# A change to a kernel

A Trainium2 kernel in raw Bass. Each change is traced through the code before it is run; then its result is given, and at the end why.

## The inputs

From the reference program:

~~~python
kernel_name = 'mk_gnn_resnorm_d1_gnn_r16_6e1e0a'
~~~

The reference program's inputs, by name, type and shape:

~~~text
x: float32 [3125, 128]
src: int32 [103125]
dst: int32 [103125]
L0_gnn_Wq1: float32 [128, 512]
L0_gnn_bq1: float32 [512]
L0_gnn_Wk1: float32 [128, 512]
L0_gnn_bk1: float32 [512]
L0_gnn_Wv1: float32 [128, 512]
L0_gnn_bv1: float32 [512]
L0_gnn_Ws1: float32 [128, 512]
L0_gnn_bs1: float32 [512]
L0_gnn_Wq2: float32 [512, 256]
L0_gnn_bq2: float32 [256]
L0_gnn_Wk2: float32 [512, 256]
L0_gnn_bk2: float32 [256]
L0_gnn_Wv2: float32 [512, 256]
L0_gnn_bv2: float32 [256]
L0_gnn_Ws2: float32 [512, 128]
L0_gnn_bs2: float32 [128]
~~~

## The kernel

This version passes the check below. Parts that the changes do not touch are left out, as marked.

~~~python
import math
from contextlib import ExitStack
import concourse.bass as bass
import concourse.mybir as mybir
F32 = mybir.dt.float32
F16 = mybir.dt.float16
BF16 = mybir.dt.bfloat16
I32 = mybir.dt.int32
ALU = mybir.AluOpType
ACT = mybir.ActivationFunctionType
AX = mybir.AxisListType
N = 3125
TP = 125
NT = N // TP
C = 128
H1, H2 = 4, 2
E = 103125
CE = 125
NCH = E // CE
CG = 11
CP = NCH // CG
# ... lines 22 to 29 left out
HALVES = ((0, 1), (2, 3))
ND = 4
NQ = len(CUTS) - ND
EXP_PARTS = ((0, 1), (2, 3), (4, 5, 6))
LEAD = 5
NORM_GROUPS = ((0, 12), (12, 23), (23, NT))
STORES_AT = {(14, 0): ((0, 6),), (14, 1): ((6, 12),), (24, 1): ((12, 18),), (NT, 0): ((18, 23), (23, NT))}
NORMS_AT = {(13, h, k): (6 * h + k - 1,) for h in range(2) for k in range(1, 7)}
NORMS_AT.update({(24, h, k): tuple(range(12 + 6 * h + k - 1, min(23, 12 + 6 * h + k))) for h in range(2) for k in range(1, 7)})
ROW_SPLIT = ((0, 112), (112, TP))
WD = 6
CB = 150
CA = -(-N // CB)
ROWS = WD * CA
WB = 6
KW = 2
PAIR = 2
BIG = 1.5 * 2.0 ** 23
NBAT = -(-N // (WD * WB))
WG = 5
NWP = WG * C
SLOTS = KW * C
# ... lines 52 to 59 stand in the diff
SOON = 4
LOG_SPLIT = ((0, 112), (112, ROWS))
SLOW = 3
MID = 1600.0
FAR = 300.0
STEEP = 2.0 ** 100
NO_COUNT = 2.0 ** -60
SCALE = float(C) ** -0.5
TINY = 1e-30
NO_EDGE = 1e28
P_UP = 2.0 ** 14
LOG_P_UP = math.log(P_UP)
V_UP = 2.0 ** 12
EXPONENT = 0x7F800000
INVERSE = 254 << 23
EPS_DENOM = 1e-16
EPS_NORM = 1e-5
def wait(eng, sem, value):
    if not (isinstance(value, int) and value <= 0):
        eng.wait_ge(sem, value)
def blocks_in(cut):
    return range(cut[0] // C, -(-cut[1] // C))
def width_of(b):
    return min(C, N - b * C)
def build(nc, x, src, dst, Wq1, bq1, Wk1, bk1, Wv1, bv1, Ws1, bs1,
          Wq2, bq2, Wk2, bk2, Wv2, bv2, Ws2, bs2, out):
    mask_dram = nc.dram_tensor("mask_scratch", (NBAT * WB * WD, CA * CB), F32, kind="Internal").ap()
    hT_dram = nc.dram_tensor("hT_scratch", (C, H1, N), F32, kind="Internal").ap()
    with ExitStack() as ctx:
        def sb(name, shape, dt=F32):
            return ctx.enter_context(nc.sbuf_tensor(name, shape, dt))
# ... lines 91 to 93 left out
        with ExitStack() as lay:
            def sb1(name, shape, dt=F32):
                return lay.enter_context(nc.sbuf_tensor(name, shape, dt))
# ... lines 97 to 111 left out
        with ExitStack() as lay:
            def sb2(name, shape, dt=F32):
                return lay.enter_context(nc.sbuf_tensor(name, shape, dt))
# ... lines 115 to 127 left out
class Scales:
    def __init__(self, nc, sb, sem, layer, H, KC, W, v_row, bias_cols, v_back, abs_w, up, bank, ident):
        self.nc, self.H, self.KC, self.W = nc, H, KC, W
        self.v_row, self.cols = v_row, bias_cols
        self.v_back, self.abs_w, self.bank, self.ident = v_back, abs_w, bank, ident
# ... lines 133 to 146 left out
    def bounds(self, pe):
        pe.wait_ge(self.s_abs, 6)
        pe.wait_ge(self.s_top, 1)
        for i in range(3):
            for k in range(self.KC):
                last = pe.matmul(self.bank[i][:, 0:self.H * C], self.top_b[:, k, :], self.abs_w[:, i, k, :],
                                 start=k == 0, stop=k == self.KC - 1)
            last.then_inc(self.s_bound, 1)
    def columns(self, pe):
        pe.wait_ge(self.s_up, 1)
        for i in range(2):
            for h in range(self.H):
                n = i * self.H + h
                last = pe.matmul(self.bank[4][:, n:n + 1], self.up[0:1, i, h * C:(h + 1) * C], self.ident[0:1, 0:1],
# ... lines 161 to 166 left out
    def power(self, dve, link, to, of):
        link(dve.tensor_scalar(to.bitcast(I32), of.bitcast(I32), EXPONENT, None, ALU.bitwise_and))
    def inverse(self, dve, link, to, of, sem=None):
        link(dve.tensor_scalar(to.bitcast(I32), of.bitcast(I32), -1, INVERSE, ALU.mult, ALU.add), sem)
# ... lines 171 to 174 left out
    def scale_bounds(self, dve, link):
        up, bound, H = self.up, self.abs_rows, self.H
        for i in range(3):
            dve.wait_ge(self.s_bound, i + 1)
            ins = dve.scalar_tensor_tensor(bound[:, i, :], self.bank[i][:, 0:H * C], TINY, bound[:, i, :], ALU.max, ALU.add)
        link(ins)
# ... lines 181 to 197 left out
    def scale_columns(self, dve, link):
        H = self.H
        dve.wait_ge(self.s_colp, 1)
        for i in range(2):
            b = self.cols[i]
            dve.tensor_tensor(b[:, :], b[:, :], self.bank[4][:, i * H:(i + 1) * H], ALU.mult).then_inc(self.s_scaled, 1)
# ... lines 204 to 210 left out
def mask_and_projections(nc, x, src, dst, Wk, bk, Wv, bv, Wq, bq, Ws, bs,
                         ident, L, mask_dram):
    xT, KT, V = L["featT"], L["KT"], L["V"]
    with ExitStack() as ctx:
        def sb(name, shape, dt=F32):
            return ctx.enter_context(nc.sbuf_tensor(name, shape, dt))
        def sem(name):
            return ctx.enter_context(nc.semaphore(name))
# ... lines 219 to 223 left out
        up_at = (H1 - 1) * N
        up = k_room[:, up_at:up_at + 3 * H1 * C].rearrange("c (i n) -> c i n", i=3)
        minus = sb("minus_ident", [C, C], F16)
        hot = sb("hot", [C, HOTS, PAIR * WB * KW * (ROWS + CB)], BF16)
        rel = sb("rel", [C, 2, NWP * KW, 2], F16)
        row_iota, col_iota = sb("row_iota", [C, ROWS], F16), sb("col_iota", [C, CB], F16)
        log = sb("log", [ROWS, LOGS, WB * CB])
        zeros = sb("zeros", [1, 512], BF16)
        pick = sb("pick", [96, C], BF16)
        bias_parts = sb("bias_parts", [96, H1 * C], BF16)
        bias_at = up_at + 3 * H1 * C
        bias_left = k_room[0:96, bias_at:bias_at + H1 * C]
        bias_high = [k_room[0:96, bias_at + (2 + i) * 256:bias_at + (3 + i) * 256].bitcast(BF16) for i in range(2, 4)]
        tiny = sb("tiny", [ROWS, 1])
        last_i, last = sb("last_i", [CP, CG], I32), sb("last", [CP, CG])
        first_dst = sb("first_dst", [CP, NWP], F16)
        ones, ones_f = sb("ones", [CP, 1], BF16), sb("ones_f", [C, 1])
        window_dst = sb("window_dst", [C, WG])
        chunk_f, skip = sb("chunk_f", [C, WG]), sb("skip_in_chunk", [C, WG])
        chunk_i, start_i = sb("chunk_i", [C, WG], I32), sb("start_i", [C, WG], I32)
        inside, many = sb("inside", [C, 1]), sb("many", [1, 1], I32)
        def late(t0, n, dt):
# ... lines 246 to 257 stand in the diff
        listed = rel[:, :, :, :].rearrange("e a n b -> e (a n b)").bitcast(F32)
        row_of, col_of = listed[0:CE, 0:NCH], listed[0:CE, NCH:2 * NCH]
        batch_iota = abs_w[0:CE, 0, 0, 0:WB * ROWS // 2].bitcast(F16)
        base = abs_w[0:CE, 1, 0, 0:NBAT]
        hot_flat = hot[0:CE, :, :].rearrange("e r n -> e (r n)")
        SH = WB * ROWS + CB
        slow_rows = [hot_flat[:, i * SH:i * SH + WB * ROWS] for i in range(2 * SLOW)]
        slow_cols = [hot_flat[:, i * SH + WB * ROWS:(i + 1) * SH] for i in range(2 * SLOW)]
        banks = ctx.enter_context(nc.psum_tensor("mask_banks", [C, 8, 512], F32))
        bank = [banks[:, i, :] for i in range(8)]
        s_last = sem("chunk_ends_loaded")
        s_x, s_wk, s_bias, s_late = (sem(n) for n in ("x_loaded", "weights_loaded", "bias_loaded", "late_loaded"))
        s_ident0, s_ident, s_minus, s_const = (sem(n) for n in ("ident_zeroed", "ident_ready", "minus_ready", "const_ready"))
        s_dve = sem("dve_chain")
        s_xtp, s_xt = sem("xT_in_psum"), sem("xT_ready")
        s_below, s_chunkp, s_chunk = sem("chunks_below_ready"), sem("chunks_counted"), sem("first_chunk_ready")
        s_probe = [sem(f"probe{n}_loaded") for n in range(WG)]
        s_start = sem("start_ready")
        s_got = [[sem(f"window_{end}{n}_loaded") for n in range(WG)] for end in ("dst", "src")]
        s_list, s_lp = sem("edge_values_ready"), sem("edge_values_in_psum")
        s_rel = [sem("row_values_ready"), sem("column_values_ready")]
        s_in, s_inp, s_many = sem("inside_ready"), sem("inside_in_psum"), sem("many_ready")
        s_hot, s_cnt, s_log = sem("hot_ready"), sem("count_in_psum"), sem("logarithm_ready")
        s_stored = [sem(f"mask_stored{i}") for i in range(LOGS)]
        s_pad = sem("value_pad_cleared")
        s_part, s_parts = sem("bias_part_chain"), sem("bias_parts_ready")
        s_up, s_hi = sem("unit_in_psum"), sem("unit_hi_ready")
        s_lowp, s_lo = sem("unit_low_in_psum"), sem("unit_low_ready")
        s_rows = sem("bias_rows_loaded")
        s_ends, s_ends_list, s_ep, s_e = (sem(n) for n in ("edge_lists_loaded", "edge_lists_converted", "ends_in_psum", "ends_ready"))
        s_ghot, s_gfree, s_gcnt, s_glog, s_gstored = (sem(n) for n in (
            "general_hot_ready", "general_hot_free", "general_count_in_psum", "general_log_free", "general_mask_stored"))
        scales = Scales(nc, sb, sem, 1, H1, 1, (Wk_sb, L["Wq"], Wv_sb), bv_sb,
                        (bk_sb, L["bq"]), L["v_back"], abs_w, up, [bank[5], bank[6], bank[7], None, bank[6]], ident)
        XG = 4
# ... lines 293 to 299 stand in the diff
        KU = H1 * NP
# ... lines 301 to 311 stand in the diff
        def col_hot(b, n):
            at = HALF + (b % PAIR * WB * KW + n) * CB
            return hot[:, b // PAIR % HOTS, at:at + CB]
        def counts(u):
            return banks[0:ROWS, BANKS_PER * u:BANKS_PER * (u + 1), 0:PER_BANK * CB]
        def window_counts(u, j, rows=C):
            return bank[BANKS_PER * u + j // PER_BANK][0:rows, j % PER_BANK * CB:(j % PER_BANK + 1) * CB]
        def unit_bank(m):
            return bank[5 + m % UNIT_BANKS]
        order = [("K", n) for n in range(KU - NT + 1)]
        for t in range(NT):
            order += [("V", t)] + ([("K", KU - NT + 1 + t)] if t < NT - 1 else [])
        LAST_AT = NBAT - 2
        unit_of = {KV_FROM + m * (LAST_AT - KV_FROM) // (UNITS - 1): m for m in range(UNITS)}
        def low_of(b):
            return next((m - 1 for c, m in unit_of.items() if c == b and m > 0), UNITS - 1 if b == LAST_AT + 1 else None)
        def unit_parts(m):
            kind, t = order[m]
            if kind == "K":
                h, (a, b) = t // NP, PIECES[t % NP]
                return [unit_bank(m)[:, 0:b - a]] + [KT[:, h, i, a:b] for i in range(2)]
            r = width_of(t)
            return ([unit_bank(m)[0:r, :].rearrange("p (h c) -> p h c", h=H1)] + [V[0:r, t, :, i, :] for i in range(2)])
        with nc.Block() as block:
            @block.sync
            def _(sp):
# ... lines 338 to 342 left out
                for ends in s_got:
                    sp.wait_ge(ends[0], 16)
                sp.dma_start(Wk_sb[:, 0, :], Wk).then_inc(s_wk, 16)
                sp.dma_start(L["Wq"][:, 0, :], Wq).then_inc(s_wk, 16)
                sp.dma_start(Wv_sb[:, 0, :], Wv).then_inc(s_wk, 16)
                for i, b in enumerate((bk, bq)):
                    sp.dma_start(scales.abs_rows[:, i, :], b.partition_broadcast(C)).then_inc(s_rows, 16)
                sp.dma_start(bv_sb[:, :], bv.partition_broadcast(C)).then_inc(s_rows, 16)
                with nc.allow_non_contiguous_dma("small bias columns"):
                    sp.dma_start(bk_sb[:, :], bk.rearrange("(h c) -> c h", c=C)).then_inc(s_bias, 16)
                    sp.dma_start(L["bq"][:, :], bq.rearrange("(h c) -> c h", c=C)).then_inc(s_bias, 16)
                sp.dma_start(L["bs"][:, :], bs.partition_broadcast(TP)).then_inc(s_late, 16)
                sp.dma_start(L["Ws"][:, 0, :], Ws).then_inc(s_late, 16)
                blocks = mask_dram.rearrange("(w j) (a b) -> (j a) w b", j=WD, b=CB)
                for b in range(NBAT):
                    sp.wait_ge(s_log, PAIRS + b + 1)
                    for r0, r1 in LOG_SPLIT:
                        sp.dma_start(blocks[r0:r1, WB * b:WB * (b + 1), :],
                                     log[r0:r1, b % LOGS, :].rearrange("p (w b) -> p w b", b=CB)
                                     ).then_inc(s_stored[b % LOGS], 16)
                for i in range(LOGS):
                    sp.wait_ge(s_stored[i], LOG_STORED * len(range(i, NBAT, LOGS)))
            @block.scalar
# ... lines 366 to 372 stand in the diff
                    act.activation(log[:, b % LOGS, :].rearrange("p (a b) -> p a b", a=BANKS_PER), counts(b % PAIRS), ACT.Ln,
                                   bias=tiny[:, 0:1], scale=math.e).then_inc(s_log, 1)
                def unit(m, part):
                    psum, *to = unit_parts(m)
# ... lines 377 to 383 stand in the diff
                            act.wait_ge(s_parts, 6)
                        ins = act.activation(to[part], psum, ACT.Identity, bias=bk_sb[:, h:h + 1])
                    else:
                        ins = act.copy(to[part], psum)
                    ins.then_inc((s_hi, s_lo)[part], 1)
                column_values(0)
                for n, g in enumerate(x_groups):
                    act.wait_ge(s_xtp, n + 1)
                    act.copy(xT[:, 0, g[0] * TP:(g[-1] + 1) * TP],
                             bank[EB[n % 2]][:, 0:len(g) * TP]).then_inc(s_xt, 1)
                act.wait_ge(s_wk, 48)
                act.wait_ge(s_rows, 48)
                scales.magnitudes(act)
                act.wait_ge(s_const, 5)
                for b in range(NBAT):
                    if b in LISTS_AT:
                        column_values(LISTS_AT.index(b) + 1)
                    if b == ROOT_AT:
                        scales.root(act)
                    if b == KV_FROM:
                        scales.wait_scaled(act)
                    logarithm(b)
# ... lines 406 to 410 left out
                act.wait_ge(s_many, 1)
                is_many = act.value_load(many[0:1, 0:1], min_val=0, max_val=1)
                with act.If(is_many > 0):
                    for i in range(LOGS):
                        act.wait_ge(s_stored[i], LOG_STORED * len(range(i, NBAT, LOGS)))
                    for which, ends in enumerate((dst, src)):
                        act.dma_start(ends_i[:, which, :], ends.rearrange("(p n) -> p n", p=CP)).then_inc(s_ends, 16)
# ... lines 418 to 432 left out
            def _(pool):
# ... lines 434 to 436 left out
                pool.iota(window_dst[:, :], [[WD * C, WG]], base=0, channel_multiplier=WD,
# ... lines 438 to 442 left out
                pool.memset(ones_f[:, :], 1.0).then_inc(s_const, 1)
# ... lines 444 to 452 left out
                def load_slots(n):
                    for which, ends in enumerate((dst, src)):
                        pool.indirect_dma_start(got[which][:, n * SLOTS:(n + 1) * SLOTS], None,
                                                ends.rearrange("(e one) -> e one", one=1),
                                                bass.IndirectOffsetOnAxis(ap=start_i[:, n:n + 1], axis=0)
                                                ).then_inc(s_got[which][n], 16)
                load_probe(0)
                pool.wait_ge(s_chunk, 2)
                load_probe(1)
                pool.wait_ge(s_start, 1)
                load_slots(0)
                for n in range(2, WG):
                    load_probe(n)
                pool.wait_ge(s_start, 2)
                for n in range(1, WG):
                    load_slots(n)
                pool.wait_ge(s_ident, 1)
                pool.tensor_scalar(minus[:, :], ident[:, :], -1.0, None, ALU.mult).then_inc(s_minus, 1)
                pool.wait_ge(scales.s_bound, 3)
                pool.iota(batch_iota, [[1, WB * ROWS]], base=0, channel_multiplier=0,
                          allow_small_or_imprecise_dtypes=True).then_inc(s_const, 1)
                pool.iota(base, [[-WB * ROWS, NBAT]], base=0, channel_multiplier=0,
                          allow_small_or_imprecise_dtypes=True).then_inc(s_const, 1)
                pool.memset(pick[:, :], 0.0).then_inc(s_part, 1)
# ... lines 477 to 482 stand in the diff
                pool.tensor_copy(bias_high[0], bias).then_inc(s_part, 1)
                pool.wait_ge(s_part, 2)
                pool.tensor_copy(bias_parts[0:32, :], bias_high[0][0:32, :]).then_inc(s_parts, 1)
                pool.tensor_tensor(bias_left, bias, bias_high[0], ALU.subtract).then_inc(s_part, 1)
                pool.wait_ge(s_part, 3)
                pool.tensor_copy(bias_high[1], bias_left).then_inc(s_part, 1)
                pool.wait_ge(s_part, 4)
                pool.tensor_copy(bias_parts[32:64, :], bias_high[1][32:64, :]).then_inc(s_parts, 1)
                pool.tensor_tensor(bias_parts[64:96, :], bias_left[64:96, :], bias_high[1][64:96, :], ALU.subtract).then_inc(s_parts, 1)
            @block.vector
            def _(dve):
                chain = [0]
                def link(ins, sem=None):
                    chain[0] += sem is None
                    ins.then_inc(sem or s_dve, 1)
                    dve.wait_ge(sem or s_dve, chain[0] if sem is None else 1)
                dve.memset(zeros[:, :], 0.0).then_inc(s_log, PAIRS)
                dve.memset(many[:, :], 0).then_inc(s_glog, PAIRS)
                dve.wait_ge(s_last, 16)
                link(dve.tensor_scalar(last[:, :], last_i[:, :], -MID, None, ALU.add))
                dve.wait_ge(s_const, 3)
                def chunks_below(w0, w1, g0, g1):
# ... lines 505 to 507 left out
                def first_chunks(w0, w1):
                    dve.wait_ge(s_chunkp, w1)
                    link(dve.tensor_scalar(chunk_f[:, w0:w1], chunks_psum(w0)[:, w0:w1], float(NCH - 1), None, ALU.min))
                    dve.tensor_copy(chunk_i[:, w0:w1], chunk_f[:, w0:w1]).then_inc(s_chunk, 1)
                chunks_below(0, 1, 0, CG)
                chunks_below(1, WG, 0, SOON)
                first_chunks(0, 1)
                chunks_below(1, WG, SOON, CG)
                first_chunks(1, WG)
                def first_slots(g0, g1):
                    for n in range(g0, g1):
                        dve.wait_ge(s_probe[n], 16)
                    G = g1 - g0
                    e0, e1 = g0 * CE, g1 * CE
                    link(dve.tensor_tensor(lower[:, e0:e1].rearrange("p (n e) -> p n e", n=G),
                                           probe[:, e0:e1].rearrange("p (n e) -> p n e", n=G),
                                           window_dst[:, g0:g1].unsqueeze(2).broadcast_to([C, G, CE]), ALU.is_lt))
                    link(dve.tensor_reduce(skip[:, g0:g1], lower[:, e0:e1].rearrange("p (n e) -> p n e", n=G), AX.X, ALU.add))
                    link(dve.scalar_tensor_tensor(skip[:, g0:g1], chunk_f[:, g0:g1], float(CE), skip[:, g0:g1], ALU.mult, ALU.add))
                    dve.tensor_scalar(start_i[:, g0:g1], skip[:, g0:g1], float(E - SLOTS), None, ALU.min).then_inc(s_start, 1)
                def slot_values(g0, g1):
                    for n in range(g0, g1):
                        for which in range(2):
                            dve.wait_ge(s_got[which][n], 16)
                    G = g1 - g0
                    a, b = g0 * SLOTS, g1 * SLOTS
                    link(dve.tensor_scalar(digit[:, a:b], got[1][:, a:b], 1.0 / CB, 0.5 / CB - 0.5, ALU.mult, ALU.add))
                    link(dve.tensor_scalar(digit[:, a:b], digit[:, a:b], BIG, BIG, ALU.add, ALU.subtract))
                    row3, dst3 = (v[:, a:b].rearrange("p (n e) -> p n e", n=G) for v in (row_v, got[0]))
                    link(dve.tensor_tensor(row3, dst3, window_dst[:, g0:g1].unsqueeze(2).broadcast_to([C, G, SLOTS]), ALU.subtract))
                    dve.scalar_tensor_tensor(row_v[:, a:b], row_v[:, a:b], float(CA), digit[:, a:b], ALU.mult, ALU.add).then_inc(s_list, 1)
# ... lines 539 to 545 stand in the diff
                        dve.wait_ge(s_rel[i], windows[-1] // C + 1)
                    wait(dve, s_cnt, PAIR * (d - HOTS + 1))
                    n = len(windows) * KW
                    for kind, (iota, width) in enumerate(((row_iota, ROWS), (col_iota, CB))):
                        values = rel[:, kind, windows[0] * KW:windows[0] * KW + n, :]
                        dve.tensor_tensor(
                            hot[:, d % HOTS, kind * HALF:kind * HALF + n * width].rearrange("e (n m two) -> e n m two", n=n, two=2),
                            iota[:, :].rearrange("e (m two) -> e m two", two=2).unsqueeze(1).broadcast_to([C, n, width // 2, 2]),
                            values.unsqueeze(2).broadcast_to([C, n, width // 2, 2]), ALU.is_equal).then_inc(s_hot, 1)
                first_slots(0, 1)
                slot_values(0, 1)
                row_values(0)
                dve.wait_ge(s_const, 7)
                for b in range(NBAT):
                    if b % PAIR == 0:
                        hots(b // PAIR)
                    if b == 0:
                        first_slots(1, WG)
# ... lines 564 to 571 stand in the diff
                        dve.wait_ge(s_bias, 32)
                        scales.scale_bounds(dve, link)
                    if b == ROOT_AT + 1:
                        scales.scale_weights(dve, link)
                    if b == ROOT_AT + 5:
                        scales.scale_columns(dve, link)
                    if b == CHECK_AFTER:
                        link(dve.tensor_scalar(valid, row_v, float(ROWS), None, ALU.is_lt))
                        link(dve.scalar_tensor_tensor(valid, row_v, 0.0, valid, ALU.is_ge, ALU.mult))
# ... lines 581 to 587 stand in the diff
                        if of == which:
                            dve.wait_ge(s_ep, n + 1)
                            to = (row_of, col_of)[which].rearrange("e (p g) -> e g p", g=CG)[:, g0:g1, :]
                            dve.tensor_copy(to, bank[EB[n % 2]][0:CE, 0:(g1 - g0) * CP].rearrange("e (g p) -> e g p", p=CP)
                                            ).then_inc(s_e, 1)
                dve.wait_ge(s_many, 1)
                is_many = dve.value_load(many[0:1, 0:1], min_val=0, max_val=1)
                with dve.If(is_many > 0):
                    dve.wait_ge(s_ends, 32)
                    dve.wait_ge(s_cnt, NBAT)
                    dve.wait_ge(s_const, CONSTS)
                    link(dve.tensor_scalar(high, ends_i[:, 1, :], 1.0 / CB, 0.5 / CB - 0.5, ALU.mult, ALU.add))
                    link(dve.tensor_scalar(high, high, BIG, BIG, ALU.add, ALU.subtract))
                    dve.scalar_tensor_tensor(ends_f[:, 0, :], ends_i[:, 0, :], float(CA), high, ALU.mult, ALU.add
                                             ).then_inc(s_ends_list, 1)
                    dve.scalar_tensor_tensor(ends_f[:, 1, :], high, -float(CB), ends_i[:, 1, :], ALU.mult, ALU.add
                                             ).then_inc(s_ends_list, 1)
                    for which in range(2):
                        ends_on_partitions(which)
                    dve.wait_ge(s_e, len(e_groups))
                    def general_hots(b, c, u):
                        for i in range(SLOW):
                            chunk = c * SLOW + i
                            dve.tensor_scalar(slow_rows[u * SLOW + i], batch_iota, row_of[:, bass.ds(chunk, 1)],
                                              base[:, bass.ds(b, 1)], ALU.subtract, ALU.is_equal)
                            ins = dve.tensor_scalar(slow_cols[u * SLOW + i], col_iota[0:CE, :], col_of[:, bass.ds(chunk, 1)],
                                                    None, ALU.is_equal)
                        ins.then_inc(s_ghot, 1)
                    with dve.Fori(0, NBAT) as b:
                        general_hots(b, 0, 0)
                        with dve.Fori(0, NCH // SLOW // 2) as c:
                            for u in range(2):
                                dve.wait_ge(s_gfree, b * (NCH // SLOW) + (2 * c + u + 1))
                                general_hots(b, 2 * c + u + 1, 1 - u)
                        dve.wait_ge(s_gfree, b * (NCH // SLOW) + NCH // SLOW)
            @block.tensor
            def _(pe):
                pe.wait_ge(s_const, 3)
                for n in range(WG):
                    pe.wait_ge(s_below, CG if n == 0 else 2 * CG)
                    for g in range(CG):
                        last_mm = pe.matmul(chunks_psum(n)[:, n:n + 1], below[:, g, n * C:(n + 1) * C], ones[:, :],
# ... lines 630 to 643 stand in the diff
                    wait(pe, s_lo, m - UNIT_BANKS + 1)
                    psum = unit_bank(m)
                    kind, t = order[m]
                    if kind == "K":
                        h, (a, b) = t // NP, PIECES[t % NP]
                        ins = pe.matmul(psum[:, 0:b - a], Wk_sb[:, 0, h * C:(h + 1) * C], xT[:, 0, a:b], start=True, stop=True,
                                        skip_group_check=True)
                    else:
                        r = width_of(t)
                        pe.wait_ge(s_parts, 6)
                        pe.matmul(psum[0:r, :], xT[:, 0, t * C:t * C + r], Wv_sb[:, 0, :], start=True, stop=False,
                                  skip_group_check=True)
                        ins = pe.matmul(psum[0:r, :], pick[:, 0:r], bias_parts[:, :], start=False, stop=True,
                                        skip_group_check=True)
                    ins.then_inc(s_up, 1)
                def unit_low(m):
                    psum, hi, _ = unit_parts(m)
                    pe.wait_ge(s_hi, m + 1)
                    kind, t = order[m]
                    r = C if kind == "K" else width_of(t)
                    pe.matmul(psum, minus[0:r, 0:r], hi, start=False, stop=True, skip_group_check=True).then_inc(s_lowp, 1)
                pe.wait_ge(s_ident, 1)
# ... lines 666 to 668 left out
                for n, g in enumerate(x_groups):
                    wait(pe, s_xt, n - 1)
                    for t in g:
                        last_mm = pe.transpose(bank[EB[n % 2]][:, (t - g[0]) * TP:(t - g[0] + 1) * TP],
                                               xres[:, t, :], ident[0:TP, 0:TP])
                    last_mm.then_inc(s_xtp, 1)
                for b in range(NBAT):
                    u = b % PAIRS
                    if b in LISTS_AT:
                        list_transposes(LISTS_AT.index(b) + 1)
                    pe.wait_ge(s_log, b + 1)
                    pe.wait_ge(s_hot, 2 * (b // PAIR) + 2)
                    for j in range(WB):
                        for k in range(KW):
                            ins = pe.matmul(window_counts(u, j), row_hot(b, j * KW + k), col_hot(b, j * KW + k),
                                            start=k == 0, stop=k == KW - 1, skip_group_check=True)
                    ins.then_inc(s_cnt, 1)
                    if b == BOUNDS_AT:
                        pe.wait_ge(s_xt, len(x_groups))
                        scales.bounds(pe)
                    if b == ROOT_AT + 2:
                        scales.columns(pe)
# ... lines 691 to 702 stand in the diff
                    if low_of(b) is not None:
                        unit_low(low_of(b))
                pe.wait_ge(s_many, 1)
                is_many = pe.value_load(many[0:1, 0:1], min_val=0, max_val=1)
                with pe.If(is_many > 0):
                    pe.wait_ge(s_log, NBAT + PAIRS)
                    pe.wait_ge(s_lo, UNITS)
                    for n, (which, g0, g1) in enumerate(e_groups):
                        pe.wait_ge(s_ends_list, 1 + which)
                        wait(pe, s_e, n - 1)
                        for g in range(g0, g1):
                            last_mm = pe.transpose(bank[EB[n % 2]][0:CE, (g - g0) * CP:(g - g0 + 1) * CP],
                                                   ends_f[:, which, g * CE:(g + 1) * CE], ident[0:CP, 0:CP])
                        last_mm.then_inc(s_ep, 1)
                    pe.wait_ge(s_e, len(e_groups))
                    def general_batch(b, u):
                        pe.wait_ge(s_glog, b + 1)
                        for j in range(BANKS_PER):
                            pe.matmul(counts(u)[:, j, :], zeros[:, 0:ROWS], zeros[:, 0:PER_BANK * CB], start=True, stop=False, skip_group_check=True)
                        CS = NCH // SLOW
                        def chunks(c, half):
                            pe.wait_ge(s_ghot, b * CS + (c + 1))
                            for i in range(SLOW):
                                for j in range(WB):
                                    ins = pe.matmul(window_counts(u, j, ROWS), slow_rows[half * SLOW + i][:, j * ROWS:(j + 1) * ROWS],
                                                    slow_cols[half * SLOW + i], start=False, stop=False, skip_group_check=True)
                            ins.then_inc(s_gfree, 1)
# ... lines 730 to 733 left out
                        for j in range(BANKS_PER):
                            ins = pe.matmul(counts(u)[:, j, 0:1], zeros[:, 0:ROWS], zeros[:, 0:1], start=False, stop=True,
                                            skip_group_check=True)
                        ins.then_inc(s_gcnt, 1)
# ... lines 738 to 742 left out
def projections2(nc, x, bs2, xres, Wk, bk, Wv, bv, Wq, bq, Ws, L, hT_dram, h_max, ident):
    hT, KT, V = L["featT"], L["KT"], L["V"]
    with ExitStack() as ctx:
        def sb(name, shape, dt=F32):
            return ctx.enter_context(nc.sbuf_tensor(name, shape, dt))
        def sem(name):
            return ctx.enter_context(nc.semaphore(name))
# ... lines 750 to 754 left out
        bank = [ctx.enter_context(nc.psum_tensor(f"proj_bank{i}", [C, 512], F32)) for i in range(5)]
# ... lines 756 to 763 left out
        scales = Scales(nc, sb, sem, 2, H2, H1, (Wk_sb, L["Wq"], Wv_sb), bv_sb,
                        (bk_sb, L["bq"]), L["v_back"], abs_w, up, bank, ident)
        with nc.Block() as block:
# ... lines 767 to 780 left out
            def _(act):
# ... lines 782 to 790 left out
                for n in range(H2 * NP):
                    h, (a, b) = n % H2, JPIECES[n // H2]
                    act.wait_ge(s_kp, n + 1)
                    wait(act, s_klo, n - 1)
                    for to in (k_now[:, n % 2, 0:b - a], KT[:, h, 0, a:b]):
                        act.activation(to, bank[n % 2][:, 0:b - a], ACT.Identity, bias=bk_sb[:, h:h + 1]).then_inc(s_k, 1)
# ... lines 797 to 808 left out
            def _(dve):
                chain = [0]
                def link(ins, sem=None):
                    chain[0] += sem is None
                    ins.then_inc(sem or s_dve, 1)
# ... lines 814 to 824 left out
                for p, (a, b) in enumerate(JPIECES):
# ... lines 826 to 830 left out
                    for t in blocks_in((a, b)):
                        r = width_of(t)
                        dve.wait_ge(s_vp, t + 1)
                        wait(dve, s_vlo, t - 1)
                        dve.tensor_tensor(v_now[0:r, t % 2, :, :].rearrange("p h c -> p (h c)"),
                                          bank[2 + t % 2][0:r, 0:H2 * C], bv_sb[0:r, :], ALU.add).then_inc(s_v, 1)
# ... lines 837 to 840 left out
            def _(pe):
# ... lines 842 to 845 left out
                for p, (a, b) in enumerate(JPIECES):
                    pe.wait_ge(s_h[p], 16)
                    for h in range(H2):
                        wait(pe, s_k, 2 * (n - 1))
                        for k in range(H1):
                            last = pe.matmul(bank[n % 2][:, 0:b - a], Wk_sb[:, k, h * C:(h + 1) * C],
# ... lines 852 to 854 left out
                    for t in blocks_in((a, b)):
                        r = width_of(t)
                        wait(pe, s_v, t - 1)
                        for k in range(H1):
                            last = pe.matmul(bank[2 + t % 2][0:r, 0:H2 * C], hT[:, k, t * C:t * C + r], Wv_sb[:, k, :],
                                             start=k == 0, stop=k == H1 - 1)
                        last.then_inc(s_vp, 1)
def attention(nc, layer, H, KC, L, mask_dram, ident, s_seen, done=(), hT_dram=None, h_max=None, xres=None, y=None, stats=None, out=None):
    featT, KT, V, v_back, Wq, Ws, bq = (L[n] for n in ("featT", "KT", "V", "v_back", "Wq", "Ws", "bq"))
    W = H * C if layer == 1 else C
    with ExitStack() as ctx:
        def sb(name, shape, dt=F32):
            return ctx.enter_context(nc.sbuf_tensor(f"{name}_l{layer}", shape, dt))
        def bank(name):
            return ctx.enter_context(nc.psum_tensor(f"{name}_l{layer}", [C, 512], F32))
        def sem(name):
            return ctx.enter_context(nc.semaphore(f"{name}_l{layer}"))
# ... lines 872 to 890 left out
        S = [bank(f"score{i}") for i in range(3)]
        T = [bank(f"transposed{i}") for i in range(2)]
        O, B_q, B_skip = bank("output"), bank("query"), bank("skip_rows")
# ... lines 894 to 945 left out
        with nc.Block() as block:
            @block.sync
            def _(sp):
# ... lines 949 to 965 left out
                def flips(s, h):
                    wait(sp, s_fv, ND * (s - 1))
# ... lines 968 to 1007 left out
            def _(pool):
# ... lines 1009 to 1013 left out
                def low_parts(s, h):
                    for p in range(ND):
                        a, b = CUTS[p]
                        half = half_of(p)
                        if p == HALVES[half][0]:
                            pool.wait_ge(s_fhi, len(HALVES) * s + half + 1)
                            wait(pool, s_flip[half][1], 16 * s)
                        pool.tensor_tensor(parts[0:TP, 1, a:b], prob[:, h % 2, a:b], parts[0:TP, 0, a:b],
                                           ALU.subtract).then_inc(s_flo, 1)
                def finish(t, h):
# ... lines 1024 to 1032 left out
                    if layer == 1:
                        if h == 0:
                            wait(pool, s_rp, t)
# ... lines 1036 to 1043 left out
                def tile(t, i, parity):
                    wait(pool, s_sp, t)
# ... lines 1046 to 1063 left out
            def _(act):
# ... lines 1065 to 1072 left out
                def rows_transposed(t):
                    act.wait_ge(s_rp, t + 1)
                    wait(act, s_stored, 16 * t)
                    wait(act, s_top, t)
# ... lines 1077 to 1083 left out
                def part_hi(s, h, half):
                    a, b = half_cols(half)
                    act.wait_ge(s_exp, EP * s + half + 1)
                    wait(act, s_flip[half][0], 16 * s)
                    wait(act, s_flo, ND * (s - 1) + HALVES[half][-1] + 1)
                    act.copy(parts[0:TP, 0, a:b], prob[:, h % 2, a:b]).then_inc(s_fhi, 1)
                def high_part(s, h, q):
                    n = len(blocks_in(CUTS[ND + q]))
                    act.wait_ge(s_tp, NQ * s + q + 1)
                    wait(act, s_pv, NQ * (s - 1) + q + 1)
                    act.copy(probT[:, q, 0, 0:n, 0:TP], flipped_in_psum(h, q, n)).then_inc(s_hi, 1)
# ... lines 1095 to 1130 left out
            def _(dve):
# ... lines 1132 to 1140 left out
                def masked_scores(s, h, p, parity):
# ... lines 1142 to 1144 left out
                    if p == 0:
                        wait(dve, s_max, s - 1)
                    if p < ND:
                        wait(dve, s_flo, ND * (s - 2) + p + 1)
# ... lines 1149 to 1152 left out
                    if p == NP - 1:
# ... lines 1154 to 1156 left out
                        wait(dve, s_w2, s - 1)
# ... lines 1158 to 1163 left out
                def weights(s, h, k):
# ... lines 1165 to 1167 left out
                    if k == 2:
                        dve.wait_ge(s_steps, 3 * s + 1)
                        dve.tensor_scalar(denom[:, :], all_total[:, :], (1.0 if layer == 1 else float(H2)) / P_UP,
# ... lines 1171 to 1174 left out
                    if k == 4:
                        dve.wait_ge(s_steps, 3 * s + 3)
                        wait(dve, s_wtd, s - 1)
                        dve.tensor_scalar(weight[:, h % 2:h % 2 + 1], neg_max[:, h % 2:h % 2 + 1], NO_EDGE, inv[:, 0:1],
                                          ALU.is_lt, ALU.mult).then_inc(s_w2, 1)
                def value_sum(s, h):
                    dve.wait_ge(s_fv, ND * (s + 1))
                    wait(dve, s_out, s - 1)
# ... lines 1183 to 1205 left out
                def tile(t, i, parity):
                    for h in range(H):
                        s = t * H + h
                        for k in range(NP):
# ... lines 1210 to 1232 left out
                            if k == 0 and h == 1:
                                dve.wait_ge(s_sp, t + 1)
                                wait(dve, s_out, t * H)
# ... lines 1236 to 1264 left out
            def _(pe):
                def query(n, t, h):
                    wait(pe, s_qs, n)
# ... lines 1268 to 1271 left out
                def scores(s, h, p):
# ... lines 1273 to 1275 left out
                    wait(pe, s_masked, NP * s + p + 1 - score_bank_back(h, p))
# ... lines 1277 to 1281 left out
                def skip_product(t):
                    pe.wait_ge(s_feat, t + 1)
                    if layer == 1:
                        wait(pe, s_r, t)
                    else:
                        wait(pe, s_skip, t)
# ... lines 1288 to 1295 left out
                def transposes(s, h, q):
                    wait(pe, s_t, NQ * s + q - 1)
# ... lines 1298 to 1307 left out
                def values(s, h, q):
                    pe.wait_ge(s_t, NQ * s + q + 1)
                    if q == 0:
                        wait(pe, s_sum, s)
# ... lines 1312 to 1360 left out
def kernel(**inputs):
# ... lines 1362 to 1367 left out
    for name in _INS:
        a = _np.ascontiguousarray(inputs[name])
        arrays[f"in_{name}"] = a
        args.append(nc.dram_tensor(f"in_{name}", a.shape, _mybir.dt.from_np(a.dtype), kind="ExternalInput").ap())
    args.append(nc.dram_tensor("out", (N, C), F32, kind="ExternalOutput").ap())
# ... lines 1373 to 1375 left out
~~~

## The check

Each version is built for the chip and then run in the instruction-level simulator with its race detector on. The run must end, and the outputs must be finite and agree with the reference within bounds. A version can fail by a data race, a semaphore race, a deadlock, NaN or inf, wrong values, a read of memory that it has not written, or a refusal by the build. The simulator fills memory that was never written with NaN and refuses most reads of bytes that still belong to an earlier tile.

## Change 1, to the kernel above

~~~diff
--- before.py
+++ after.py
@@ -52,8 +52,9 @@
 PER_BANK = 512 // CB
 BANKS_PER = WB // PER_BANK
 PAIRS = 2
-LARGEST_AFTER, LISTS_AFTER, BOUNDS_AT, SCALE_AFTER, ROOT_AT, KV_FROM, CHECK_AFTER = 1, 5, 4, 7, 8, 15, 17
-LISTS_AT = (9, 10, 12, 13)
+LARGEST_AFTER, BOUNDS_AT, SCALE_AFTER, ROOT_AT, KV_FROM, CHECK_AFTER = 1, 2, 5, 6, 13, 31
+SLOTS_AFTER, LISTS_AT = (11, 17, 23, 29), (13, 19, 25, 31)
+KEPT_BLOCKS = 10
 HOTS = 3
 LOGS = 4
 UNIT_BANKS = 3
@@ -246,12 +247,12 @@
             return V[:, t0:t0 + n, :, :, :].rearrange("p t h a c -> p (t h a c)").bitcast(dt)
         below = V[0:CP, 0:7, :, :, :].rearrange("p t h a c -> p (t h a c)").bitcast(BF16)[:, 0:CG * NWP
                                                                    ].rearrange("p (g w) -> p g w", g=CG)
-        got = [late(10, 3, I32)[:, 0:WG * SLOTS], late(13, 3, I32)[:, 0:WG * SLOTS]]
+        got = [late(KEPT_BLOCKS, 3, I32)[:, 0:WG * SLOTS], late(13, 3, I32)[:, 0:WG * SLOTS]]
         digit = late(16, 3, F32)[:, 0:WG * SLOTS]
         row_v, col_v = late(19, 3, F32)[:, 0:WG * SLOTS], late(22, 3, F32)[:, 0:WG * SLOTS]
         probe = late(7, 2, I32)[:, 0:WG * CE]
         lower = late(0, 2, F32)[:, 0:WG * CE]
-        valid = late(3, 3, F32)[:, 0:WG * SLOTS]
+        valid = late(KEPT_BLOCKS, 3, F32)[:, 0:WG * SLOTS]
         ends_i = hot[0:CP, 1, 0:4 * CG * CE].bitcast(I32).rearrange("p (a n) -> p a n", a=2)
         ends_f = ends_i.bitcast(F32)
         high = hot[0:CP, 2, 0:2 * CG * CE].bitcast(F32)
@@ -293,7 +294,7 @@
         x_groups = [range(a, min(a + XG, NT)) for a in range(0, NT, XG)]
         EG = 6
         e_groups = [(w, g, min(g + EG, CG)) for w in range(2) for g in range(0, CG, EG)]
-        EB, LIST_BANKS, CHUNK_BANK = (5, 6), (7, 4), 4
+        EB, LIST_BANK, COUNT_BANK = (5, 6), 4, 7
         LOG_STORED = 16 * len(LOG_SPLIT)
         HALF = PAIR * WB * KW * ROWS
         CONSTS = 9
@@ -301,11 +302,13 @@
         UNITS = KU + NT
         def window_values(kind, n):
             return rel[:, kind, n * C * KW:(n + 1) * C * KW, :].rearrange("e (w k) two -> e w k two", k=KW)
-        def psum_values(kind):
-            return (bank[LIST_BANKS[kind]][:, 0:KW * C].rearrange("e (k w) -> e w k", k=KW)
+        def list_psum(kind, n):
+            return bank[COUNT_BANK if n == kind == 0 else LIST_BANK][:, kind * KW * C:(kind + 1) * KW * C]
+        def psum_values(kind, n):
+            return (list_psum(kind, n).rearrange("e (k w) -> e w k", k=KW)
                     .unsqueeze(3).broadcast_to([C, C, KW, 2]))
         def chunks_psum(n):
-            return bank[CHUNK_BANK if n == 0 else LIST_BANKS[0]]
+            return bank[COUNT_BANK if n == 0 else LIST_BANK]
         def row_hot(b, n):
             at = (b % PAIR * WB * KW + n) * ROWS
             return hot[:, b // PAIR % HOTS, at:at + C]
@@ -366,7 +369,7 @@
             def _(act):
                 def column_values(n):
                     act.wait_ge(s_lp, n + 1)
-                    act.copy(window_values(1, n), psum_values(1)).then_inc(s_rel[1], 1)
+                    act.copy(window_values(1, n), psum_values(1, n)).then_inc(s_rel[1], 1)
                 def logarithm(b):
                     act.wait_ge(s_cnt, b + 1)
                     wait(act, s_stored[b % LOGS], LOG_STORED * (b // LOGS))
@@ -377,7 +380,10 @@
                     act.wait_ge((s_up, s_lowp)[part], m + 1)
                     kind, t = order[m]
                     if kind == "V" and part == 0:
-                        act.wait_ge(s_pad, 1)
+                        if t < KEPT_BLOCKS:
+                            act.wait_ge(s_start, 2)
+                        else:
+                            act.wait_ge(s_pad, 1)
                     if kind == "K":
                         h = t // NP
                         if h == H1 - 1:
@@ -477,6 +483,9 @@
                 pool.wait_ge(s_part, 1)
                 for i in range(3):
                     pool.memset(pick[32 * i:32 * i + 1, :], 1.0).then_inc(s_parts, 1)
+                for ends in s_got:
+                    for loaded in ends:
+                        pool.wait_ge(loaded, 16)
                 scales.wait_rows(pool)
                 pool.wait_ge(s_parts, 3)
                 bias = bv_sb[0:96, :]
@@ -539,7 +548,8 @@
                     dve.scalar_tensor_tensor(col_v[:, a:b], digit[:, a:b], -float(CB), got[1][:, a:b], ALU.mult, ALU.add).then_inc(s_list, 1)
                 def row_values(n):
                     dve.wait_ge(s_lp, n + 1)
-                    dve.tensor_scalar(window_values(0, n), psum_values(0), -FAR, FAR, ALU.max, ALU.min).then_inc(s_rel[0], 1)
+                    wait(dve, s_rel[1], n + 1 if n > 0 else 0)
+                    dve.tensor_scalar(window_values(0, n), psum_values(0, n), -FAR, FAR, ALU.max, ALU.min).then_inc(s_rel[0], 1)
                 def hots(d):
                     windows = range(d * PAIR * WB, min((d + 1) * PAIR, NBAT) * WB)
                     for i in range(2):
@@ -564,8 +574,9 @@
                     if b == LARGEST_AFTER:
                         dve.wait_ge(s_xt, len(x_groups))
                         scales.largest(dve, link, xT[:, :, :].rearrange("c k (t n) -> c k t n", n=TP))
-                    if b == LISTS_AFTER:
-                        slot_values(1, WG)
+                    if b in SLOTS_AFTER:
+                        n = SLOTS_AFTER.index(b) + 1
+                        slot_values(n, n + 1)
                     if b - 1 in LISTS_AT:
                         row_values(LISTS_AT.index(b - 1) + 1)
                     if b == SCALE_AFTER:
@@ -581,7 +592,7 @@
                         dve.tensor_reduce(inside[:, :], valid, AX.X, ALU.add).then_inc(s_in, 1)
                     if b == CHECK_AFTER + 4:
                         dve.wait_ge(s_inp, 1)
-                        dve.tensor_scalar(many[:, :], bank[CHUNK_BANK][0:1, 511:512], float(E), None, ALU.is_lt).then_inc(s_many, 1)
+                        dve.tensor_scalar(many[:, :], bank[LIST_BANK][0:1, 511:512], float(E), None, ALU.is_lt).then_inc(s_many, 1)
                         dve.memset(V[:, NT - 1, :, :, :], 0.0).then_inc(s_pad, 1)
                 def ends_on_partitions(which):
                     for n, (of, g0, g1) in enumerate(e_groups):
@@ -630,14 +641,14 @@
                                             start=g == 0, stop=g == CG - 1)
                     last_mm.then_inc(s_chunkp, 1)
                 def list_transposes(n):
-                    pe.wait_ge(s_list, 2 if n == 0 else 4)
+                    pe.wait_ge(s_list, 2 * n + 2)
                     for i in range(2):
                         wait(pe, s_rel[i], n)
                     if n > 0:
                         pe.wait_ge(scales.s_ratio, 1)
                     for i, values in enumerate((row_v, col_v)):
                         for k in range(KW):
-                            ins = pe.transpose(bank[LIST_BANKS[i]][:, k * C:(k + 1) * C],
+                            ins = pe.transpose(list_psum(i, n)[:, k * C:(k + 1) * C],
                                                values[:, n * SLOTS + k * C:n * SLOTS + (k + 1) * C], ident[:, :])
                     ins.then_inc(s_lp, 1)
                 def unit(m):
@@ -691,12 +702,11 @@
                     if b == CHECK_AFTER + 1:
                         pe.wait_ge(s_in, 1)
                         pe.wait_ge(s_const, 4)
-                        pe.wait_ge(s_rel[1], WG)
-                        pe.matmul(bank[CHUNK_BANK][0:1, 511:512], inside[:, :], ones_f[:, :], start=True, stop=True).then_inc(s_inp, 1)
+                        for kind in range(2):
+                            pe.wait_ge(s_rel[kind], WG)
+                        pe.matmul(bank[LIST_BANK][0:1, 511:512], inside[:, :], ones_f[:, :], start=True, stop=True).then_inc(s_inp, 1)
                     if b == KV_FROM:
                         scales.wait_weights(pe)
-                        for kind in range(2):
-                            pe.wait_ge(s_rel[kind], WG)
                         pe.wait_ge(s_minus, 1)
                     if b in unit_of:
                         unit(unit_of[b])
~~~

### Trace

1. Hunks in order.
 - Constants: BOUNDS_AT 4→2, SCALE_AFTER 7→5, ROOT_AT 8→6, KV_FROM 15→13, CHECK_AFTER 17→31. Slot values are split over batches 11, 17, 23, 29, lists move to 13, 19, 25, 31, and KEPT_BLOCKS = 10.
 - `got[0]` keeps V blocks 10–12. `valid` moves from V blocks 3–5 onto those same blocks.
 - Bank names: LIST_BANK = 4, COUNT_BANK = 7.
 - `list_psum`, `psum_values(kind, n)` and `chunks_psum` are new or changed.
 - ACT `column_values` reads the new place. ACT V units wait on `s_start` for t < 10 and on `s_pad` otherwise.
 - Pool waits on all ten `s_got` semaphores.
 - DVE `row_values` waits on `s_rel[1]`; slot values come one window at a time; `many` reads bank 4.
 - PE list waits become `2 * n + 2`, the transposes target `list_psum`, the `s_rel` waits move from KV_FROM to the check matmul, and that matmul writes bank 4.

2. Sizes: ROWS = 126, NBAT = 87, SLOTS = 256, NWP = 640. One V block is 4·2·128 two-byte elements, 2048 B. A WG·SLOTS fp32 array is 5120 B and fits three blocks. `below` is 11·640·2 = 14080 B of the 14336 B in blocks 0–6. `lower` has blocks 0–1, `probe` 7–8, `got` 10–15, `digit` 16–18, `row_v` 19–21, `col_v` 22–24. Blocks 0–9 hold only `below`, `lower` and `probe`.

3. Chunk counting. Window 0 goes to bank 7 column 0, windows 1–4 to bank 4 columns 1–4. `first_chunks(0, 1)` reads bank 7 after `s_chunkp` ≥ 1, and PE's next matmuls go to bank 4, so there is no collision. `first_chunks(1, WG)` reads `chunks_psum(1)`, bank 4 columns 1:5, after `s_chunkp` ≥ 5. Both reads are linked, so they end before `slot_values(0, 1)` raises `s_list` to 2, which is what `list_transposes(0)` needs.

4. List 0. The row part is bank 7 columns 0:256, the column part bank 4 columns 256:512. DVE and ACT read at the same time but in different banks. The Trainium skill's PSUM page makes two readers in one bank and quadrant a collision; here the banks differ.

5. Lists 1–4. Both parts sit in bank 4, columns 0:256 and 256:512. Can ACT and DVE read together? ACT reads after `s_lp` ≥ n+1 and increments `s_rel[1]` to n+1. DVE has `wait(dve, s_rel[1], n + 1 if n > 0 else 0)`, so for n = 1 it waits for 2. Can PE overwrite early? `list_transposes(n)` waits `s_rel[i]` ≥ n for both kinds, so list n−1 has been read. Every access to the bank is serialized. Each transpose has its own columns and nothing accumulates there.

6. List counts. Each `slot_values` call adds 2 to `s_list`. After window 0 it is 2; at DVE b=11 it is 4, at 17 it is 6, at 23 it is 8, at 29 it is 10. PE asks 4 at b=13, 6 at 19, 8 at 25, 10 at 31. `window_dst[:, g0:g1]` broadcast with G = 1 is the form window 0 already uses.

7. Are values in time for `hots(d)`? It waits `s_rel` ≥ (12d+11)//128+1. Two is first asked at d=10, b=20; `row_values(1)` runs at b=14. Three is asked at d=21, b=42, with `row_values(2)` at b=20. Four is asked at d=32, b=64, with `row_values(3)` at 26. Five is asked once the last window reaches 512, d=42 (515), b=84, with `row_values(4)` at 32. No self-wait arises. At DVE b=14 the needs are PE's and ACT's b=13 starts, which depend on batches up to 12 and on the slot values of b=11.

8. Bounds at b=2 write banks 5, 6, 7. Banks 5 and 6 held x transposes; PE waits `s_xt` ≥ `len(x_groups)`. Bank 7 held list 0 rows; PE at b=2 has waited `s_hot` ≥ 4, and `hots` follows `s_rel[0]` ≥ 1. `s_top` has its DVE source in `largest` at b=1, which waits only for `s_xt`; the magnitudes are issued by ACT before its loop. No cycle is found. The bodies of `largest` and `magnitudes` are left out.

9. Scale chain. DVE bounds at b=5, ACT root at 6, DVE weights at 7, PE columns at 8 (bank 6), DVE columns at 11, ACT and PE waits at 13. The spacing from root to units stays seven batches. Unit m is at 13 + 72m//52: m=0 at 13 (bank 5), m=1 at 14 (bank 6), m=2 at 15 (bank 7), m=26 at 49, m=52 at 85. Is bank 6 free at 14? PE waits `s_hot` ≥ 16, whose increment comes from `hots(7)` at DVE b=14, behind `scale_columns` at 11. The Trainium skill calls the VectorE queue strict FIFO and says the next op does not start until the pipe empties, so that read has ended. Bank 7 at 15 was last read by the linked scale bounds of b=5.

10. The removed `s_rel` waits at KV_FROM guarded bank 7 against lists. Lists 1–4 no longer touch it, and list 0 was closed in step 8. Units never use bank 4, so their overlap with lists at 13–32 is disjoint.

11. Early V writes. There are 28 K units, the first 4 leading, so V block t has m = 4+2t. V0 is at b=18, V9 (m=22) at b=43, V10 (m=24) at b=46. Does `s_start` ≥ 2 cover blocks 0–9? The second increment comes from `first_slots(1, WG)`, after all probe DMAs were waited for and the linked reads of `probe` and `lower` ended. DVE had also waited `s_chunkp` ≥ 5, after PE's last read of `below`. Those blocks are free. V10 and later wait `s_pad`, raised at DVE b=35.

12. `valid` over `got[0]`. The last read of `got[0]` is the linked row subtraction in `slot_values(4, 5)` at b=29, and each window's DMA was waited for by `s_got`. `valid` is first written at b=31, with all of `row_v` filled by then. The aliasing closes, and V10 comes long after.

13. Check matmul. PE b=32 waits `s_in` (DVE b=31) and `s_rel` ≥ 5 for both kinds. Does DVE's `row_values(4)` at b=32 need that matmul? It needs `s_lp` ≥ 5 from PE b=31 and `s_rel[1]` ≥ 5 from ACT b=31; `hots(16)` needs `s_cnt` ≥ 28. No cycle. DVE reads bank 4 at [0, 511] at b=35 after `s_inp`, and the reader and the writer both name LIST_BANK. The pad memset of block 24 hits `col_v` window 4, whose transposes precede `s_inp` on PE. PE completes matmuls in order, per the Trainium skill.

14. Pool's added waits. All ten DMAs are issued earlier on Pool itself, after `s_start` ≥ 2, which DVE raises at b=0. Nothing they need depends on `s_parts`. The K units of head 3, which overlay `up` and the bias scratch, begin with K index 21, m=39, b=67, under the `s_parts` ≥ 6 wait. Lines 219–223, which place the weights and `k_room`, are left out; the printed list buffers are all in V, so K units at 13 do not cross them.

15. Forecast: no fault found. The riskiest new access is the shared bank 4, closed by `wait(dve, s_rel[1], n + 1 if n > 0 else 0)` with PE's `wait(pe, s_rel[i], n)`. Second is the V write before `s_pad`, closed by `act.wait_ge(s_start, 2)`. The remaining doubt lies in the left-out scale and layout lines. The version is expected to pass.

Verdict before the run: it passes the check (chance of passing: 87 in 100).

### Result

The version failed with a data race.

~~~text
RaceCondition: Single-core race (core 0)
READ(V1) without proper synchronization with prior op WRITE(V1) which is DVE instruction #115, but this READ is only synchronized with DVE instructions through #114.
Prior Instruction I-1279 : DVE TensorScalarPtr wait:S[dve_chain]>=32 out=[dt.float32@V1_set+10752:[[12800, 128], [1, 256]]] in=[dt.float32@V1_set+10752:[[12800, 128], [1, 256]], 21, dt.float32@V1_set+9216:[[12800, 128], [1, 256]]] op0=AluOpType.mult reverse0=False op1=AluOpType.add reverse1=False apply_transpose=False is_tensor_scalar_addr=False is_scalar_tensor_tensor=True is_tensor_tensor_scan=False negate_second_output=False  update:S[edge_values_ready]++1
Current Instruction I-1286 : DVE TensorScalarPtr out=[dt.float32@V1_set+5120:[[12800, 128], [1, 1280]]] in=[dt.float32@V1_set+9728:[[12800, 128], [1, 1280]], 126] op0=AluOpType.is_lt reverse0=False op1=AluOpType.bypass reverse1=False apply_transpose=False is_tensor_scalar_addr=False is_scalar_tensor_tensor=False is_tensor_tensor_scan=False negate_second_output=False  update:S[dve_chain]++1
~~~

## Trying a fix

The read, I-1286, is the first `valid` operation: it writes 5120, block 10, and reads 1280 `row_v` values from 9728. The prior write, I-1279, fills `row_v` for window 4: 9728 + 4·256 = 10752. Its `dve_chain` wait covers the subtraction before it; its own increment goes to `s_list`, printed as `edge_values_ready`, and DVE never waits on it before the read. Previously all slots were written at b=5, and `row_values(4)`, at b=14, waited for `s_lp` behind PE's `s_list` wait before the check at 17. With `SLOTS_AFTER` ending at 29 and `CHECK_AFTER` at 31, `row_values(4)` comes only at 32. Step 12 took issue order for completion. DVE must wait for all 2·WG = 10 increments; a wait at the check keeps the new schedule.

~~~diff
--- before.py
+++ after.py
@@ -588,4 +588,5 @@
                         scales.scale_columns(dve, link)
                     if b == CHECK_AFTER:
+                        dve.wait_ge(s_list, 2 * WG)
                         link(dve.tensor_scalar(valid, row_v, float(ROWS), None, ALU.is_lt))
                         link(dve.scalar_tensor_tensor(valid, row_v, 0.0, valid, ALU.is_ge, ALU.mult))
~~~

All ten `s_list` increments are issued by DVE before the new wait, two per window, so reaching 10 proves that the window 4 write has landed. No later increment exists, and the wait depends on no other engine, so it adds no cycle. The second `valid` operation follows a link. No space changes. What remains is a fault hidden behind this one, in the moved scale steps, early V writes or left-out layout, which looks unlikely. Chance of passing: 88 in 100.

The patched version passed the check.

The passing run confirms that the wait closes the reported race; it was not run on a chip. The patch cures the fault and keeps the new schedule. The count 10 also covers the last `col_v` write, which the check does not read. The cause's "all slots were written at b=5" is false: window 0 came before the loop, and `slot_values(1, WG)` at b=5 wrote windows 1–4.

## Why change 1 failed

The rule comes from the message: a DVE read of bytes that an earlier DVE instruction wrote must be covered by a wait or an explicit drain; queue order does not count.

Before the change the links in `scale_bounds` at b=7 already covered the writes of b=5, and a second cover ran through PE. In the failing version it still does for the earlier windows: `row_values(3)` at b=26 waits `s_lp` ≥ 4, behind PE's `s_list` ≥ 8. Nor does `hots(15)` at b=30 help window 4: it waits `s_cnt` ≥ 26, PE's batch 25, which again implies only 8.

A chip is likely unharmed: the `col_v` write and two `hots(15)` operations stand between, and the Trainium skill's VectorE page measured that one intervening DVE operation removes the stale read. Not run on a chip.

The trace in hindsight. Step 12 went wrong at "with all of `row_v` filled by then". It checked the read of `got[0]` but not the `row_v` input. Step 6 had the increments (10 at b=29) and step 13 placed `row_values(4)` at b=32, one batch after the check; set side by side, they would have shown that no DVE wait reaches 10 by b=31.

Step 9 leaned on the pipe drain, though the VectorE page adds that a next operation that is not held starts earlier. Its conclusion stands: the case is a PE write after a DVE read, the increment of `hots(7)` comes behind that read in one FIFO queue, and the patched version passed with it unchanged. Step 14 put all ten loads after `s_start` ≥ 2; the two of window 0 are issued after `s_start` ≥ 1, which does not change its conclusion. The recounted unit and list schedules hold.

To carry over. When a change moves producers and consumers on one DVE queue, find for each unlinked write the wait that covers it before the next DVE read of its bytes; if that cover ran through another engine's handshake, check that the handshake still comes before the read.
